# A change to a kernel

A Trainium2 kernel in raw Bass. Each change is traced through the code before it is run; then its result is given, and at the end why.

## The inputs

From the reference program:

~~~python
kernel_name = 'mk_flamingo_gated_d1_seqx_r2_3d3e7c'
~~~

The reference program's inputs, by name, type and shape:

~~~text
x: float32 [8, 224, 1024]
ctx_2048: float32 [8, 750, 1024]
g_xattn: float32 [1]
g_ffn: float32 [1]
L0_xattn_Wq: float32 [1024, 1024]
L0_xattn_Wk: float32 [1024, 1024]
L0_xattn_Wv: float32 [1024, 1024]
L0_ffn_w1: float32 [2816, 1024]
L0_ffn_w2: float32 [2816, 1024]
L0_ffn_w3: float32 [1024, 2816]
~~~

## The kernel

This version passes the check below. Parts that the changes do not touch are left out, as marked.

~~~python
from contextlib import ExitStack
import concourse.bass as bass
from concourse import mybir
ALU = mybir.AluOpType
ACT = mybir.ActivationFunctionType
AX_X = mybir.AxisListType.X
F32 = mybir.dt.float32
F32R = mybir.dt.float32r
F16 = mybir.dt.float16
BF16 = mybir.dt.bfloat16
P = 128
B, S, D = 8, 224, 1024
SK = 750
NH, DH = 32, 32
F = 2816
KC = D // P
TOK = B * S
NT = TOK // P
KT, KW = 6, 125
G, HG = 4, 8
GC = HG * DH
U = G * B
NQ = 4 * KT
VW = 3 * DH + 1
SHIFT = 7
LAG = 3
OLAG = SHIFT + LAG + 6
NP = HG // 2
HD2 = 2 * DH
LNLAG = 3
QCOLS = (slice(0, P), slice(S - P, S))
QSAVED = ((0, P), (2 * P - S, P))
LT = 112
NL = TOK // LT
FJ = F // P
CH = ((0, 512), (512, 512), (1024, 512), (1536, 256))
MP = 2 * P
NM = TOK // MP
WPAIRS = 3 * FJ // 2
LN_EPS, RMS_EPS, Q_EPS = 1e-5, 1e-6, 1e-8
SCALE = float(DH) ** -0.5
ROOT = float(DH) ** 0.5
LN128 = 4.852030263919617
def wait(eng, sem, n):
    if not isinstance(n, int) or n > 0:
        eng.wait_ge(sem, n)
def flamingo_kernel(nc, x_d, ctx_d, wq_d, wkv_d, wffn_d, gates_d, out_d):
    qst_d = nc.dram_tensor("q_pairs", [G, NP, P, TOK], F16, kind="Internal").ap()
    att_d = nc.dram_tensor("attention", [U, S, GC], F32, kind="Internal").ap()
    cn_d = nc.dram_tensor("x1_normalised", [TOK, 2, D], F16, kind="Internal").ap()
    x1_d = nc.dram_tensor("x_after_attention", [TOK, D], F32, kind="Internal").ap()
    hid_d = nc.dram_tensor("hidden", [P, FJ, 2, TOK], F16, kind="Internal").ap()
    top = ExitStack()
    def sem(name):
        return top.enter_context(nc.semaphore(name))
    def sb(scope, name, shape, dt):
        return scope.enter_context(nc.sbuf_tensor(name, shape, dt))
    with top:
# ... lines 59 to 61 left out
        mhalf = sb(top, "mhalf", [P, 16], F32)
        mone = sb(top, "mone", [P, HG], F32)
        lneps = sb(top, "lneps", [P, 1], F32)
        rmseps = sb(top, "rmseps", [P, 16], F32)
# ... lines 66 to 69 left out
        thr = sb(top, "thr", [P, 3, 3], F32)
        oraw = sb(top, "oraw", [P, 2, 2, HG, VW], F32)
        osum = sb(top, "osum", [P, HG, DH], F32)
        oinv = sb(top, "oinv", [P, HG], F32)
        oatt = sb(top, "oatt", [P, 2, 2, HG, DH], F32)
        cst = sb(top, "cst", [LT, 2, 6], F32)
        cag = sb(top, "cag", [LT, 4, 2], F32)
        cve = sb(top, "cve", [LT, 1], F32)
        crs = sb(top, "crs", [LT, 4, 1], F32)
        ps = top.enter_context(nc.psum_tensor("ps", [P, 8, 512], F32))
        def bank(b, dt=F32):
            v = ps[:, b, :]
            return v if dt == F32 else v.bitcast(dt)
        ab = ExitStack()
        wkhi = sb(ab, "wkhi", [P, KC, 512], F32R)
        wklo = sb(ab, "wklo", [P, KC, 512], F32R)
        wkraw = sb(ab, "wkraw", [P, KC, 512], F32)
        pa = ExitStack()
        wqraw = sb(pa, "wqraw", [P, 4, D], F32)
        wqhi = sb(pa, "wqhi", [P, KC, D], F32R)
        wqlo = sb(pa, "wqlo", [P, KC, D], F32R)
        xraw = sb(pa, "xraw", [P, 2, D], F32)
        xn = sb(pa, "xn", [P, D], F32)
        xhi = sb(pa, "xhi", [P, 2, D], F32R)
        xlo = sb(pa, "xlo", [P, 2, D], F32R)
        qsq = sb(pa, "qsq", [P, 16, DH], F32)
        qhat = sb(pa, "qhat", [P, 16, DH], F32)
        qnat = sb(pa, "qnat", [P, 2, 16, 2, DH], F16)
        qTs = sb(pa, "qTs", [P, 2, 2 * NP, P], F16)
        bst = sb(pa, "bst", [P, 2, 6], F32)
        bag = sb(pa, "bag", [P, 2, 2], F32)
        vep = sb(pa, "vep", [P, 1], F32)
        xrs = sb(pa, "xrs", [P, 2, 1], F32)
        qss = sb(pa, "qss", [P, 16], F32)
        qms = sb(pa, "qms", [P, 16], F32)
        qrs = sb(pa, "qrs", [P, 16], F32)
        pa.close()
        pb = ExitStack()
        craw = sb(pb, "craw", [P, 3, KC, KW], F32)
        chi = sb(pb, "chi", [P, 2, KC, KW], F32R)
        clo = sb(pb, "clo", [P, 2, KC, KW], F32R)
        kst = sb(pb, "kst", [P, 2, HG, SK], F16)
        val = sb(pb, "val", [P, 2, KT, HG, VW], BF16)
        qT = sb(pb, "qT", [P, 2, HG, S], F16)
        pf = sb(pb, "pf", [P, 6, 2 * S], F32)
        phi = sb(pb, "phi", [P, 6, 2, S], F16)
        plo = sb(pb, "plo", [P, 6, 2, S], F16)
        ksq = sb(pb, "ksq", [P, HG, DH], F32)
        khat = sb(pb, "khat", [P, HG, DH], F32)
        knat = sb(pb, "knat", [P, 2, HG, 2, DH], F16)
        vres = sb(pb, "vres", [P, HG, DH], F32)
        kss = sb(pb, "kss", [P, HG], F32)
        kms = sb(pb, "kms", [P, HG], F32)
        krs = sb(pb, "krs", [P, HG], F32)
        kpair = sb(pb, "kpair", [P, 2, NP, SK], F16)
        gbuf = sb(pb, "gbuf", [P, 2, 2, D], F32)
        pb.close()
        ab.close()
        def ln_slot_memory(scope, n):
            return (sb(scope, f"cx{n}", [LT, D], F32), sb(scope, f"ca{n}", [LT, D], F32),
                    sb(scope, f"cn{n}", [LT, 2, D], F16))
        ln_mem = {2: ln_slot_memory(top, 2), 3: ln_slot_memory(top, 3)}
        early = ExitStack()
        ln_mem[1] = ln_slot_memory(early, 1)
        ln_mem[0] = ln_slot_memory(early, 0)
        early.close()
        w3q = sb(top, "w3q", [P, FJ, D], BF16)
        pc = ExitStack()
        xnTh = sb(pc, "xnTh", [P, KC, TOK], F16)
# ... lines 139 to 177 left out
        v3_ready = sem("v3_ready")
# ... lines 179 to 200 left out
        def tiles_of_x(eng, step):
            for i in range(NT):
                step(i, i % 2, i if i >= NT - 2 else False)
        def units(eng, unit, group=None):
            for u in range(U):
                if group and u % B == 0:
                    group(u // B)
                unit(u, u % 2, min(u, 2), u % B, u // B, u >= (G - 1) * B + LNLAG)
            unit(U, 0, U, None, None, False)
            unit(U + 1, 1, U + 1, None, None, False)
        def projects(k):
            return k < U
        def attends(k, r, lag):
            return (k >= 2 or (k == 1 and r >= lag)) and k <= U or (k == U + 1 and r < lag)
        def behind(k, t, n):
            if k == 0:
                return t >= n
            return k < U or (k == U and t < n)
        LN_FIRST = {10: 2, 11: 4, 12: 7, 13: 8}
        LN_SLOT = {10: 2, 11: 3, 12: 1, 13: 0, 14: 2, 15: 3}
        def ln_tiles(u, k, t, ln, stage):
            after = {"add": 0, "stats": 1, "norm": 2, "low": 2 if ln else 3}[stage]
            if ln:
                i = 2 * (u - (G - 1) * B - LNLAG)
                return [i + h for h in range(2) if t - 3 * h == after]
            return [i for i, n in LN_FIRST.items() if k >= U and n == (k - U) * KT + t - after]
        def ln_slot(i):
            return LN_SLOT.get(i, 0)
        def ln_uses(i):
            return sum(ln_slot(n) == ln_slot(i) for n in range(i))
        X_TRANSPOSED = ((0, 1, 2, 3, 4), (5, 6, 7), (8, 9, 10), (11, 12), (13,), (14, 15), (), ())
        X_OUT = (range(0, 11), range(11, 13), range(13, 16), ())
        def phase_a_over(eng):
            eng.wait_ge(qTa_ready, 2 * NT)
            eng.wait_ge(qTb_ready, 2 * NT)
        def phase_b_over(eng):
            eng.wait_ge(pv_done, NQ * U)
            eng.wait_ge(o_ready, 8 * U)
            eng.wait_ge(gall_ready, 1)
        block = top.enter_context(nc.Block())
        @block.sync
        def _(sp):
# ... lines 243 to 250 left out
            def save_q(h, i, c):
                sp.wait_ge(qTa_ready, h + 1)
                sp.wait_ge(qTb_ready, h + 1)
                for g in range(2):
                    sp.dma_start(qst_d[2 * c + g, :, :, i * P:i * P + P].rearrange("p r t -> r p t"),
                                 qTs[:, c, NP * g:NP * g + NP, :]).then_inc(q_saved[c], 16)
            def step_a(i, par, last):
                if not last:
                    sp.wait_ge(xn_ready, i + 1)
                    sp.dma_start(xraw[:, par, :], x_d[i + 2, :, :]).then_inc(x_in[par], 16)
                if not (isinstance(i, int) and i == 0):
                    save_q(2 * i - 2, i - 1, 0)
                    save_q(2 * i - 1, i - 1, 1)
            def load_ctx(T, slot, idx):
                wait(sp, clo_ready, T - 2)
                sp.dma_start(craw[:, slot, :, :], ctx_d[idx, :, :, :]).then_inc(ctx_in[slot], 16)
            tiles_of_x(sp, step_a)
            sp.wait_ge(wqlo_ready, KC)
# ... lines 269 to 274 left out
            def save_att(a, par, qts=(0, 1)):
                sp.wait_ge(att_ready, 2 * a + 1 + qts[-1])
                for qt in qts:
                    r0, r1 = QSAVED[qt]
                    q0 = QCOLS[qt].start
                    sp.dma_start(att_d[a, q0 + r0:q0 + r1, :],
                                 oatt[r0:r1, par, qt, :, :].rearrange("p h d -> p (h d)")
                                 ).then_inc(att_saved[par], 16)
            def load_w(j, s):
                for m in range(3):
                    sp.dma_start(wraw[:, 1 - s, m, :], wffn_d[m * (FJ // 2) + j, :, s, :]).then_inc(w_in[s], 16)
            def ln_load(i):
# ... lines 287 to 289 left out
                else:
                    sp.wait_ge(kv_ready, KT * U)
                sp.wait_ge(att_saved[b % 2], 32 * (((G - 1) * B + b) // 2 + 1) - (16 if i == NL - 2 else 0))
                wait(sp, ln_saved[s], 32 * ln_uses(i))
                cx, ca, _ = ln_mem[s]
# ... lines 295 to 299 left out
            def ln_save(i):
                s = ln_slot(i)
                _, ca, cn = ln_mem[s]
                sp.wait_ge(cnl_ready, i + 1)
                sp.dma_start(x1_d[i * LT:i * LT + LT, :], ca[:, :]).then_inc(ln_saved[s], 16)
                sp.dma_start(cn_d[i * LT:i * LT + LT, :, :], cn[:, :, :]).then_inc(ln_saved[s], 16)
            def stack_k(v, part):
                t0, t1 = ((0, 4), (4, KT))[part]
                sp.wait_ge(kpair_ready, v * KT + t1)
                if v >= 2:
                    sp.wait_ge(s_ready, (v - 1) * NQ)
                for i in range(2):
                    for s in range(2):
                        sp.dma_start(kst[HD2 * i:HD2 * i + HD2, v % 2, s:HG:2, KW * t0:KW * t1],
                                     kpair[HD2 * s:HD2 * s + HD2, v % 2, :, KW * t0:KW * t1]
                                     ).then_inc(kst_in[v % 2][part], 16)
            def unit_b(u, par, k, b, g, ln):
                if projects(k):
                    for t in range(KT):
# ... lines 319 to 322 left out
                        if t == 4 and k >= 1:
                            stack_k(u - 1, 1)
                        if t == KT - 1:
                            if k >= 2:
                                sp.wait_ge(s_ready, (u - 1) * NQ)
                            for i in range(4):
                                for s in range(2):
                                    r0 = HD2 * s + DH * (i // 2)
                                    sp.dma_start(qT[DH * i:DH * i + DH, par, s:HG:2, :],
                                                 qst_d[g, :, r0:r0 + DH, b * S:b * S + S].rearrange("p r t -> r p t")
                                                 ).then_inc(q_in[par], 16)
# ... lines 334 to 341 left out
                            if k >= 2:
                                sp.wait_ge(gsum_ready, u * 2 - 2)
                            sp.dma_start(gbuf[:, par, :, :], wffn_d[u, :, :, :]).then_inc(gw_in[par], 16)
                if k == U:
                    load_ctx(U * KT, 0, 0)
                    stack_k(U - 1, 0)
                    sp.wait_ge(gsum_ready, 2 * U - 2)
                    sp.dma_start(gbuf[:, 0, :, :], wffn_d[U, :, :, :]).then_inc(gw_in[0], 16)
                if k == U:
                    save_att(U - 3, 1)
                    stack_k(U - 1, 1)
                    for i in (10, 11):
                        ln_load(i)
                    ln_save(9)
                    save_att(U - 2, 0)
                    for i in (12, 13):
                        ln_load(i)
                    sp.wait_ge(gsum_ready, 2 * WPAIRS)
                    for i in range(2):
                        for h in range(2):
                            sp.wait_ge(kst_in[i][h], 64 * (U // 2))
                    load_w(0, 0)
                    ln_save(10)
                    ln_save(11)
            def prefetch_w(g):
                sp.wait_ge(wklo_ready, KC * g)
                sp.dma_start(wkraw[:, :, :], wkv_d[g, :, :, :]).then_inc(wk_in, 16)
            for u in range(U):
                g = u // B
                unit_b(u, u % 2, min(u, 2), u % B, g, u >= (G - 1) * B + LNLAG)
                if u == 0 or (u % B == 1 and 0 < g < G - 1):
                    prefetch_w(g + 1)
            unit_b(U, 0, U, None, None, False)
            unit_b(U + 1, 1, U + 1, None, None, False)
            phase_b_over(sp)
            def load_stage(i):
                s = ln_slot(i)
                sp.wait_ge(ln_saved[s], 32 * (ln_uses(i) + 1))
                wait(sp, cnT_ready, i - 3)
                sp.dma_start(stage[:, i % 4, :, :], cn_d[i * LT:i * LT + LT, :, :]).then_inc(stage_in[i % 4], 16)
            for i in range(4):
                load_stage(i)
            load_stage(4)
# ... lines 385 to 401 left out
            def load_hid(m, par):
                sp.dma_start(hid[par][:, :, :, :], hid_d[:, :, :, bass.ds(m * MP, MP)]).then_inc(hid_in[par], 16)
            def save_hid(j, s, last=False):
                for c, (c0, n) in enumerate(CH):
                    if last and c == 1:
                        sp.wait_ge(hid_saved[0], 32 * FJ - 16)
                        sp.wait_ge(wquant_ready, 3 * FJ)
                        sp.wait_ge(h_ready, 4 * (FJ - 1))
                        load_hid(0, 0)
                    sp.wait_ge(hl_ready, j * 4 + (c + 1))
                    sp.dma_start(hid_d[:, j, :, c0:c0 + n], hh[:, c % 2, :, 0:n]).then_inc(hid_saved[c % 2], 16)
            for pair in range(1, FJ // 2):
                for s in range(2):
# ... lines 415 to 421 left out
            def load_x1(m, tt):
                sp.dma_start(x1b[:, tt, :], x1_d[bass.ds(m * MP + tt * P, P), :]).then_inc(x1_in[tt], 16)
            def save_out(m, tt):
                sp.wait_ge(ob_ready, m * 2 + tt + 1)
                sp.dma_start(out_d[bass.ds(m * MP + tt * P, P), :], ob[:, tt, :]).then_inc(out_saved[tt], 16)
# ... lines 427 to 429 left out
            def step_d(m, par, more_x1, more_hid):
                if more_hid:
                    sp.wait_ge(y_ready, m * 2 + 2)
                    load_hid(m + 2, par)
                for tt in range(2):
                    save_out(m, tt)
                    if more_x1:
                        load_x1(m + 1, tt)
# ... lines 438 to 459 left out
            def x_rstd(i, par):
                pool.wait_ge(mv_ready, i + 1)
                wait(pool, xrs_ready, i)
                pool.tensor_tensor(vep[:, :], bag[:, par, 1:2], lneps[:, :], ALU.add).then_inc(vep_ready, 1)
                pool.wait_ge(vep_ready, i + 1)
                wait(pool, xn_ready, i - 1)
                pool.tensor_tensor(xrs[:, par, :], vep[:, :], mhalf[:, 0:1], ALU.pow).then_inc(xrs_ready, 1)
            def q_rstd(h):
                pool.wait_ge(qss_ready, h + 1)
                wait(pool, qrs_ready, h)
                pool.tensor_tensor(qms[:, :], qss[:, :], rmseps[:, :], ALU.add).then_inc(qms_ready, 1)
                pool.wait_ge(qms_ready, h + 1)
                wait(pool, qhat_ready, h)
                pool.tensor_tensor(qrs[:, :], qms[:, :], mhalf[:, :], ALU.pow).then_inc(qrs_ready, 1)
            x_rstd(0, 0)
            x_rstd(1, 1)
            def step_a(i, par, last):
                q_rstd(2 * i)
                q_rstd(2 * i + 1)
                if not last:
                    x_rstd(i + 2, par)
            tiles_of_x(pool, step_a)
            phase_a_over(pool)
            def k_rstd(T):
                pool.wait_ge(kss_ready, T + 1)
                wait(pool, krs_ready, T)
                pool.tensor_tensor(kms[0:KW, :], kss[0:KW, :], rmseps[0:KW, 0:HG], ALU.add
                                   ).then_inc(kms_ready, 1)
                pool.wait_ge(kms_ready, T + 1)
                wait(pool, khat_ready, T)
                pool.tensor_tensor(krs[0:KW, :], kms[0:KW, :], mhalf[0:KW, 0:HG], ALU.pow
                                   ).then_inc(krs_ready, 1)
# ... lines 492 to 513 left out
            def ln_add(i):
                s = ln_slot(i)
                cx, ca, _ = ln_mem[s]
                pool.wait_ge(lx_in[s], 80 * (ln_uses(i) + 1))
                pool.tensor_tensor(ca[:, :], ca[:, :], cx[:, :], ALU.add).then_inc(x1_ready, 1)
            def ln_rstd(i):
                s = ln_slot(i)
                pool.wait_ge(lmv_ready, i + 1)
                wait(pool, lrs_ready, i)
                pool.tensor_tensor(cve[:, :], cag[:, s, 1:2], lneps[0:LT, :], ALU.add).then_inc(lve_ready, 1)
                pool.wait_ge(lve_ready, i + 1)
                pool.tensor_tensor(crs[:, s, :], cve[:, :], mhalf[0:LT, 0:1], ALU.pow).then_inc(lrs_ready, 1)
            def ln_low(i):
                cx, _, cn = ln_mem[ln_slot(i)]
                pool.wait_ge(cnh_ready, i + 1)
                pool.tensor_tensor(cn[:, 1, :], cx[:, :], cn[:, 0, :], ALU.subtract).then_inc(cnl_ready, 1)
            def unit_b(u, par, k, b, g, ln):
                for t in range(KT):
                    if behind(k, t, 1):
                        k_rstd(u * KT + (t - 1))
                    if k >= 2 and t in (3, 4):
                        attend_out(u - 2, par, t - 3)
                    for i in ln_tiles(u, k, t, ln, "low"):
                        ln_low(i)
                    for i in ln_tiles(u, k, t, ln, "add"):
                        ln_add(i)
                    for i in ln_tiles(u, k, t, ln, "stats"):
                        ln_rstd(i)
# ... lines 542 to 550 left out
        def _(act):
            act.wait_ge(gates_in, 16)
            act.activation(tanhs[:, :], gates[:, :], ACT.Tanh).then_inc(tanh_ready, 1)
            def x_high(i, par):
                act.wait_ge(xT_ready, i + 1)
                wait(act, q_ready, 2 * (i - 1))
                act.activation(xhi[:, par, :], ps[:, 0:2, :].rearrange("p b n -> p (b n)"), ACT.Copy
                               ).then_inc(xhi_ready, 1)
# ... lines 559 to 562 left out
            def w_high(g, kcs=range(KC)):
                act.wait_ge(wk_in, g * 16 + 16)
                if g:
                    act.wait_ge(kv_ready, g * (B * KT))
                for kc in kcs:
                    act.activation(wkhi[:, kc, :], wkraw[:, kc, :], ACT.Copy).then_inc(wkhi_ready, 1)
            def half(h, c):
                b = 2 + c
                act.wait_ge(q_ready, h + 1)
                wait(act, qss_ready, h)
                act.activation(qsq[:, :, :], bank(b).rearrange("p (h d) -> p h d", d=DH), ACT.Square
                               ).then_inc(qsq_ready, 1)
            def half_high(h, c):
                act.wait_ge(qhat_ready, h + 1)
                wait(act, qT_ready, h - 1)
                act.activation(qnat[:, c, :, 0, :], qhat[:, :, :], ACT.Copy).then_inc(qhi_ready, 1)
            def half_out(h, i, c):
                act.wait_ge(qT_ready, h + 1)
                if not isinstance(i, int) or i > 0:
                    act.wait_ge(q_saved[c], i * 32)
                act.activation(qTs[:, c, 0:NP, :], bank(4 + 2 * c, F16).rearrange("p (h n) -> p h n", n=P)[:, 0:NP, :],
                               ACT.Copy).then_inc(qTa_ready, 1)
# ... lines 585 to 598 left out
            for c in range(2):
                half_out(2 * NT - 2 + c, NT - 1, c)
            phase_a_over(act)
            def ln_high(i):
                cx, _, cn = ln_mem[ln_slot(i)]
                act.wait_ge(cn_ready, i + 1)
                act.activation(cn[:, 0, :], cx[:, :], ACT.Copy).then_inc(cnh_ready, 1)
            def ctx_high(T, par, slot, use):
                act.wait_ge(ctx_in[slot], use)
                wait(act, kv_ready, T - 1)
                act.activation(chi[:, par, :, :], craw[:, slot, :, :], ACT.Copy).then_inc(chi_ready, 1)
            ctx_high(0, 0, 0, 16)
            def group_b(g):
                if not (isinstance(g, int) and g == 0):
                    w_high(g)
            def unit_b(u, par, k, b, g, ln):
                for r in range(NQ):
                    t, j = r // 4, r % 4
                    Tb = u * KT + (t - 1)
                    pt = (par * KT + t - 1) % 2
                    vt = (t - 1) % KT
                    vp = par if t >= 1 else 1 - par
                    def value_high():
                        wait(act, pv_done, (u - 1) * NQ - 2 if t == 1 else (u - 1) * NQ if t > 1
                             else (u - 2) * NQ)
                        act.activation(val[0:KW, vp, vt, :, DH:2 * DH],
                                       bank(pt)[0:KW, GC:2 * GC].rearrange("p (h d) -> p h d", d=DH),
                                       ACT.Copy).then_inc(v1_ready, 1)
                    if j == 0 and behind(k, t, 1):
                        act.wait_ge(kv_ready, Tb + 1)
                        wait(act, kss_ready, Tb)
                        act.activation(ksq[0:KW, :, :],
                                       bank(pt)[0:KW, 0:GC].rearrange("p (h d) -> p h d", d=DH), ACT.Square
                                       ).then_inc(ksq_ready, 1)
                        if t != 1:
                            value_high()
                    if j == 1 and projects(k):
                        tn = par * KT + t + 1
                        slot = tn % 3
                        uses = (u - par) * 32 + 16 * (tn // 3 + 1)
                        ctx_high(u * KT + (t + 1), tn % 2, slot, uses)
                    if j == 3 and behind(k, t, 1):
                        act.wait_ge(vres_ready, Tb + 1)
                        act.activation(val[0:KW, vp, vt, :, 2 * DH:3 * DH], vres[0:KW, :, :], ACT.Copy
                                       ).then_inc(v2_ready, 1)
                        act.wait_ge(khat_ready, Tb + 1)
                        wait(act, kT_ready, Tb - 1)
                        act.activation(knat[0:KW, pt, :, 0, :], khat[0:KW, :, :], ACT.Copy).then_inc(khi_ready, 1)
                    if (r - OLAG) % 6 == 0 and attends(k, r, OLAG):
                        w = (r - OLAG) // 6
                        pr, op = (w % 4), (par if w < 0 else 1 - par)
                        act.wait_ge(pv_done, (u - 1) * NQ + 6 * w + 6)
                        if w == 0:
                            wait(act, att_ready, (u - 2) * 2)
                        for qt in range(2):
                            c0 = 2 * VW * qt
                            act.activation(oraw[:, op, qt, 2 * pr:2 * pr + 2, :],
                                           bank(6 + pr % 2)[:, c0:c0 + 2 * VW].rearrange(
                                               "p (h d) -> p h d", d=VW), ACT.Copy).then_inc(o_ready, 1)
                    if attends(k, r, SHIFT + 1):
                        e = r - SHIFT - 1
                        R = (u - 1) * NQ + e
                        act.wait_ge(p_ready, R + 1)
                        if not (k == 1 and e < 6):
                            act.wait_ge(pv_done, R - 5)
                        act.activation(phi[0:KW, e % 6, :, :],
                                       pf[0:KW, e % 6, :].rearrange("p (t n) -> p t n", t=2), ACT.Copy
                                       ).then_inc(phi_ready, 1)
                    if attends(k, r, SHIFT):
                        e = r - SHIFT
                        R = (u - 1) * NQ + e
# ... lines 670 to 681 left out
            def x_out(i):
                act.wait_ge(cnT_ready, i + 1)
                act.activation(xnTh[:, :, i * LT:i * LT + LT],
                               bank(4 + 2 * (i % 2), F16).rearrange("p (k n) -> p k n", n=P)[:, :, 0:LT],
                               ACT.Copy).then_inc(xnTh_ready, 1)
# ... lines 687 to 705 left out
        def _(dve):
            def x_norm(i, par):
                dve.wait_ge(x_in[par], (i - par) * 8 + 16)
                wait(dve, mv_ready, i)
                wait(dve, xn_ready, i - 1)
                for c in range(2):
                    dve.bn_stats(bst[:, c, :], xraw[:, par, 512 * c:512 * c + 512])
                dve.drain()
                dve.bn_aggr(bag[:, par, :], bst[:, :, :]).then_inc(mv_ready, 1)
            def x_norm2(i, par):
                dve.wait_ge(xrs_ready, i + 1)
                wait(dve, xT_ready, i)
                dve.tensor_scalar(xn[:, :], xraw[:, par, :], bag[:, par, 0:1], xrs[:, par, :], ALU.subtract,
                                  ALU.mult).then_inc(xn_ready, 1)
            def x_low(i, par):
                dve.wait_ge(xhi_ready, i + 1)
                dve.tensor_tensor(xlo[:, par, :], ps[:, 0:2, :].rearrange("p b n -> p (b n)"),
                                  xhi[:, par, :].bitcast(F32), ALU.subtract).then_inc(xlo_ready, 1)
# ... lines 724 to 732 left out
            def w_low(g, kcs=range(KC)):
                for kc in kcs:
                    dve.wait_ge(wkhi_ready, g * KC + (kc + 1))
                    dve.tensor_tensor(wklo[:, kc, :], wkraw[:, kc, :], wkhi[:, kc, :].bitcast(F32),
                                      ALU.subtract).then_inc(wklo_ready, 1)
            def half_sums(h):
                dve.wait_ge(qsq_ready, h + 1)
                wait(dve, qrs_ready, h)
                dve.tensor_reduce(qss[:, :], qsq[:, :, :], AX_X, ALU.add).then_inc(qss_ready, 1)
            def half_norm(h, c):
                dve.wait_ge(qrs_ready, h + 1)
                wait(dve, qlo_ready, h)
                dve.scalar_tensor_tensor(out=qhat[:, :, :], in0=bank(2 + c).rearrange("p (h d) -> p h d", d=DH),
                                         scalar=ROOT, in1=qrs[:, :].unsqueeze(2).to_broadcast([P, 16, DH]),
                                         op0=ALU.mult, op1=ALU.mult).then_inc(qhat_ready, 1)
            def half_low(h, c):
                dve.wait_ge(qhi_ready, h + 1)
                dve.tensor_tensor(qnat[:, c, :, 1, :], qhat[:, :, :], qnat[:, c, :, 0, :], ALU.subtract
                                  ).then_inc(qlo_ready, 1)
            def half_out(h, i, c):
                dve.wait_ge(qT_ready, h + 1)
                if not isinstance(i, int) or i > 0:
                    dve.wait_ge(q_saved[c], i * 32)
                dve.tensor_copy(qTs[:, c, NP:2 * NP, :],
                                bank(5 + 2 * c, F16).rearrange("p (h n) -> p h n", n=P)[:, 0:NP, :]
                                ).then_inc(qTb_ready, 1)
# ... lines 759 to 781 left out
            phase_a_over(dve)
            dve.memset(val[:, :, :, :, 3 * DH:VW], 1.0).then_inc(v3_ready, 1)
            def ln_stats(i):
                s = ln_slot(i)
                ca = ln_mem[s][1]
                dve.wait_ge(x1_ready, i + 1)
                wait(dve, lmv_ready, i)
                for c in range(2):
                    dve.bn_stats(cst[:, c, :], ca[:, 512 * c:512 * c + 512])
                dve.drain()
                dve.bn_aggr(cag[:, s, :], cst[:, :, :]).then_inc(lmv_ready, 1)
            def ln_norm(i):
                s = ln_slot(i)
                cx, ca, _ = ln_mem[s]
                dve.wait_ge(lrs_ready, i + 1)
                dve.tensor_scalar(cx[:, :], ca[:, :], cag[:, s, 0:1], crs[:, s, :], ALU.subtract, ALU.mult
                                  ).then_inc(cn_ready, 1)
            def ctx_low(T, par, slot):
                dve.wait_ge(chi_ready, T + 1)
                dve.tensor_tensor(clo[:, par, :, :], craw[:, slot, :, :], chi[:, par, :, :].bitcast(F32),
                                  ALU.subtract).then_inc(clo_ready, 1)
            ctx_low(0, 0, 0)
            def group_b(g):
                if not (isinstance(g, int) and g == 0):
                    w_low(g)
            def quantise(j, pair, s, ms=range(3)):
                dve.wait_ge(w_in[s], pair * 48 + 48)
                for m in ms:
# ... lines 810 to 814 left out
                    if m < 2:
                        if m == 0:
                            wait(dve, h_ready, (j - 1) * 4)
                        dst = w12q[:, s, m, :, :].rearrange("p k n -> p (k n)")
                    else:
                        if isinstance(j, int) and j == 0:
                            for n in (12, 13):
                                dve.wait_ge(ln_saved[ln_slot(n)], 32 * (ln_uses(n) + 1))
                        dst = w3q[:, j, :]
                    dve.scalar_tensor_tensor(out=dst, in0=wraw[:, 1 - s, m, :], scalar=thr[:, 1, m:m + 1],
                                             in1=wneg[:, :], op0=ALU.is_gt, op1=ALU.subtract
                                             ).then_inc(wquant_ready, 1)
            def weight_sums():
                dve.wait_ge(gsum_ready, 2 * WPAIRS)
                dve.tensor_reduce(gmat[:, :], gsum[:, :].rearrange("p (m n) -> p m n", m=3), AX_X, ALU.add
                                  ).then_inc(gmat_ready, 1)
            def thresholds():
                dve.wait_ge(gall_ready, 1)
                dve.tensor_scalar(thr[:, 0, :], bank(0)[:, 0:3], 1.0 / (F * D), Q_EPS, ALU.mult, ALU.add
                                  ).then_inc(thr_step, 1)
                dve.wait_ge(thr_step, 1)
                dve.tensor_scalar(thr[:, 1, :], thr[:, 0, :], 0.5, None, ALU.mult).then_inc(thr_step, 1)
                dve.tensor_scalar(thr[:, 2, :], thr[:, 0, :], -0.5, None, ALU.mult).then_inc(thr_step, 1)
                dve.wait_ge(thr_step, 3)
            def unit_b(u, par, k, b, g, ln):
                for r in range(NQ):
                    t, j = r // 4, r % 4
                    Tb = u * KT + (t - 1)
                    pt = (par * KT + t - 1) % 2
                    vt = (t - 1) % KT
                    vp = par if t >= 1 else 1 - par
                    if k == U and r == 20:
                        weight_sums()
                    if k == U + 1 and r == 4:
                        thresholds()
                    if k == U + 1 and r == 6:
                        quantise(0, 0, 0, (0, 1))
                    if j == 0 and behind(k, t, 2):
                        dve.wait_ge(khi_ready, Tb)
                        dve.tensor_tensor(knat[0:KW, 1 - pt, :, 1, :], khat[0:KW, :, :],
                                          knat[0:KW, 1 - pt, :, 0, :], ALU.subtract).then_inc(klo_ready, 1)
                    if j == 0 and behind(k, t, 1):
                        dve.wait_ge(ksq_ready, Tb + 1)
                        wait(dve, krs_ready, Tb)
                        dve.tensor_reduce(kss[0:KW, :], ksq[0:KW, :, :], AX_X, ALU.add).then_inc(kss_ready, 1)
                    if j == (2 if t == 1 else 1) and behind(k, t, 1):
                        dve.wait_ge(v1_ready, Tb + 1)
                        if k or t > 1:
                            dve.wait_ge(v3_ready, Tb + 1)
                        dve.tensor_tensor(vres[0:KW, :, :],
                                          bank(pt)[0:KW, GC:2 * GC].rearrange("p (h d) -> p h d", d=DH),
                                          val[0:KW, vp, vt, :, DH:2 * DH], ALU.subtract
                                          ).then_inc(vres_ready, 1)
                    if j == 1 and projects(k):
                        tn = par * KT + t + 1
                        ctx_low(u * KT + (t + 1), tn % 2, tn % 3)
                    if j == 2 and behind(k, t, 1):
                        dve.wait_ge(krs_ready, Tb + 1)
                        wait(dve, klo_ready, Tb)
                        dve.scalar_tensor_tensor(
                            out=khat[0:KW, :, :], in0=bank(pt)[0:KW, 0:GC].rearrange("p (h d) -> p h d", d=DH),
                            scalar=ROOT, in1=krs[0:KW, :].unsqueeze(2).to_broadcast([KW, HG, DH]),
                            op0=ALU.mult, op1=ALU.mult).then_inc(khat_ready, 1)
                    if j == 2 and behind(k, t, 2):
                        tt = (t - 2) % KT
                        kp = par if t >= 2 else 1 - par
                        v = u if t >= 2 else u - 1
                        dve.wait_ge(kT_ready, Tb)
                        wait(dve, kst_in[kp][tt // 4], 64 * (v // 2))
# ... lines 884 to 886 left out
                    if j == 3 and behind(k, t, 1):
                        dve.wait_ge(v2_ready, Tb + 1)
                        dve.tensor_tensor(val[0:KW, vp, vt, :, 0:DH], vres[0:KW, :, :],
                                          val[0:KW, vp, vt, :, 2 * DH:3 * DH], ALU.subtract
                                          ).then_inc(v3_ready, 1)
                    if r in (7, 15) and k <= U:
                        a = r // 8
# ... lines 894 to 897 left out
                    if attends(k, r, SHIFT + 1):
                        e = r - SHIFT - 1
                        dve.wait_ge(phi_ready, (u - 1) * NQ + e + 1)
                        dve.tensor_tensor(plo[0:KW, e % 6, :, :],
                                          pf[0:KW, e % 6, :].rearrange("p (t n) -> p t n", t=2),
                                          phi[0:KW, e % 6, :, :], ALU.subtract).then_inc(plo_ready, 1)
                    if j == (0 if ln else 2):
                        for i in ln_tiles(u, k, t, ln, "stats"):
# ... lines 906 to 912 left out
            def x_out(i):
                dve.wait_ge(cnT_ready, i + 1)
                dve.tensor_copy(xnTl[:, :, i * LT:i * LT + LT],
                                bank(5 + 2 * (i % 2), F16).rearrange("p (k n) -> p k n", n=P)[:, :, 0:LT]
                                ).then_inc(xnTl_ready, 1)
# ... lines 918 to 950 left out
            def result(m, par, first):
                for tt in range(2):
                    dve.wait_ge(y_ready, m * 2 + tt + 1)
                    dve.wait_ge(x1_in[tt], m * 16 + 16)
                    if not first:
                        dve.wait_ge(out_saved[tt], m * 16)
                    b0 = 4 * par + 2 * tt
                    dve.scalar_tensor_tensor(out=ob[:, tt, :], in0=ps[:, b0:b0 + 2, :].rearrange("p b n -> p (b n)"),
                                             scalar=tanhs[:, 1:2], in1=x1b[:, tt, :], op0=ALU.mult,
                                             op1=ALU.add).then_inc(ob_ready, 1)
# ... lines 961 to 965 left out
        def _(pe):
            pe.wait_ge(consts_ready, 7)
            def x_transpose(i):
                pe.wait_ge(xn_ready, i + 1)
                wait(pe, xlo_ready, i)
                for kc in range(KC):
                    mm = pe.transpose(ps[:, kc // 4, (kc % 4) * P:(kc % 4) * P + P],
                                      xn[:, kc * P:kc * P + P], ident[:, :])
                mm.then_inc(xT_ready, 1)
            def q_half(h, i, par, c, first):
                pe.wait_ge(xlo_ready, i + 1)
                wait(pe, qhat_ready, h - 1)
                for kc in range(KC):
                    if first:
                        pe.wait_ge(wqlo_ready, kc + 1)
                    cols = slice(512 * c, 512 * c + 512)
                    for n, (a, w) in enumerate(((xhi, wqhi), (xhi, wqlo), (xlo, wqhi))):
                        mm = pe.matmul(bank(2 + c), a[:, par, kc * P:kc * P + P], w[:, kc, cols],
                                       start=(kc == 0 and n == 0), stop=(kc == KC - 1 and n == 2))
                mm.then_inc(q_ready, 1)
            def q_stack(h, c):
                pe.wait_ge(qlo_ready, h + 1)
                wait(pe, qTa_ready, h - 1)
                wait(pe, qTb_ready, h - 1)
                for n in range(2 * NP):
                    b = 4 + 2 * c + n // NP
                    mm = pe.transpose(bank(b, F16)[:, (n % NP) * P:(n % NP) * P + P],
                                      qnat[:, c, 2 * n:2 * n + 2, :, :].rearrange("p h a d -> p (h a d)"), identh[:, :])
                mm.then_inc(qT_ready, 1)
            x_transpose(0)
            def step_a(i, par, last):
                first = isinstance(i, int) and i == 0
                for c in range(2):
                    q_half(2 * i + c, i, par, c, first and c == 0)
                    if not first:
                        q_stack(2 * i - 2 + c, c)
                    if c == 0 and (not last or last == NT - 2):
                        x_transpose(i + 1)
# ... lines 1004 to 1006 left out
            phase_a_over(pe)
            pe.wait_ge(v3_ready, 1)
            def unit_b(u, par, k, b, g, ln):
                for r in range(NQ):
                    t, j = r // 4, r % 4
                    T = u * KT + t
                    pt = (par * KT + t) % 2
                    if k == U + 1 and r == 0:
                        pe.wait_ge(gmat_ready, 1)
                        pe.matmul(bank(0)[:, 0:3], ones[:, :], gmat[:, :], start=True, stop=True
                                  ).then_inc(gall_ready, 1)
                    if projects(k):
# ... lines 1019 to 1023 left out
                        for kc in (2 * j, 2 * j + 1):
                            if t == 0 and par == 0 and (k == 0 or not (isinstance(g, int) and g == 0)) and not ln:
                                pe.wait_ge(wklo_ready, g * KC + (kc + 1))
                            for n, (a, w) in enumerate(((chi, wkhi), (chi, wklo), (clo, wkhi))):
                                mm = pe.matmul(bank(pt)[0:KW, :], a[:, pt, kc, :], w[:, kc, :],
                                               start=(kc == 0 and n == 0), stop=(kc == KC - 1 and n == 2))
                        if j == 3:
                            mm.then_inc(kv_ready, 1)
                    if attends(k, r, SHIFT):
                        e = r - SHIFT
                        ap = 1 - par if e >= 0 else par
                        hd, c = (e % NQ) // 3, e % 3
                        R = (u - 1) * NQ + e
                        if e in (0, 2):
                            pe.wait_ge(kst_in[ap][e // 2], 64 * ((u - 1) // 2 + 1))
                        if e == 0:
                            pe.wait_ge(q_in[ap], 128 * ((u - 1) // 2 + 1))
                        if not (k == 1 and e < 3):
                            pe.wait_ge(p_ready, R - 2)
                        for n in range(2):
                            kt = 2 * c + n
                            mm = pe.matmul(bank(3 + e % 3)[0:KW, S * n:S * n + S],
                                           kst[:, ap, hd, KW * kt:KW * kt + KW], qT[:, ap, hd, :],
                                           start=True, stop=True)
                        mm.then_inc(s_ready, 1)
                    if attends(k, r, SHIFT + LAG):
                        e = r - SHIFT - LAG
                        ap = 1 - par if e >= 0 else par
                        hd, c = (e % NQ) // 3, e % 3
                        R = (u - 1) * NQ + e
                        sl = e % 6
                        pair = hd // 2
                        if e == 0:
                            pe.wait_ge(v3_ready, u * KT + 1)
                        if e % 6 == 0 and not (k == 1 and e < 12):
                            pe.wait_ge(o_ready, (u - 1) * 8 + 2 * (e // 6) - 2)
                        pe.wait_ge(plo_ready, R + 1)
                        for qt, q in enumerate(QCOLS):
                            c0 = 2 * VW * qt + VW * (hd % 2)
                            o = bank(6 + pair % 2)
                            for n in range(2):
                                kt = 2 * c + n
                                mm = pe.matmul(o[:, c0:c0 + VW], phi[0:KW, sl, n, q], val[0:KW, ap, kt, hd, :],
                                               start=(e % 6 == 0 and qt == 0 and n == 0), stop=False,
                                               skip_group_check=True)
                                mm = pe.matmul(o[:, c0 + DH:c0 + VW], plo[0:KW, sl, n, q],
                                               val[0:KW, ap, kt, hd, DH:VW], start=False,
                                               stop=(e % 6 == 5 and n == 1), skip_group_check=True)
                        mm.then_inc(pv_done, 1)
                    if j == 1 and behind(k, t, 2):
                        pn = pt
                        pe.wait_ge(klo_ready, T - 1)
                        wait(pe, kpair_ready, T - 2)
                        for h in range(NP):
                            mm = pe.transpose(bank(2, F16)[:, h * P:h * P + KW],
                                              knat[0:KW, pn, 2 * h:2 * h + 2, :, :].rearrange("p h a d -> p (h a d)"),
                                              identh[0:KW, 0:KW])
                        mm.then_inc(kT_ready, 1)
            units(pe, unit_b)
            phase_b_over(pe)
            def xn_transpose(i):
                pe.wait_ge(stage_in[i % 4], 16 * (i // 4 + 1))
                wait(pe, xnTh_ready, i - 1)
                wait(pe, xnTl_ready, i - 1)
                for part in range(2):
                    for kc in range(KC):
                        mm = pe.transpose(bank(4 + 2 * (i % 2) + part, F16)[:, kc * P:kc * P + LT],
                                          stage[:, i % 4, part, kc * P:kc * P + P], identh[0:LT, 0:LT])
                mm.then_inc(cnT_ready, 1)
            for i in X_TRANSPOSED[0]:
                xn_transpose(i)
            def hidden(j, s, first):
                if first:
                    pe.wait_ge(thr_step, 3)
                pe.wait_ge(wquant_ready, j * 3 + 2)
                for c, (c0, n) in enumerate(CH):
                    if first:
                        pe.wait_ge(xnTh_ready, -(-(c0 + n) // LT))
                        pe.wait_ge(xnTl_ready, -(-(c0 + n) // LT))
                    if not (first and c < 2):
                        pe.wait_ge(hf_ready, j * 4 + c - 1)
                    for m in range(2):
                        o = bank(2 * m + c % 2)[:, 0:n]
                        for kc in range(KC):
                            for part, xt in enumerate((xnTh, xnTl)):
                                mm = pe.matmul(o, w12q[:, s, m, kc, :], xt[:, kc, c0:c0 + n],
                                               start=(kc == 0 and part == 0), stop=(kc == KC - 1 and part == 1))
                        if first and m == 0:
                            for i in X_TRANSPOSED[2 * c + 1]:
                                xn_transpose(i)
                    mm.then_inc(h_ready, 1)
                    if first and c < 3:
                        for i in X_TRANSPOSED[2 * c + 2]:
# ... lines 1117 to 1124 left out
            def result(m, par, first):
                pe.wait_ge(hid_in[par], (m - par) * 8 + 16)
                for tt in range(2):
                    if not first:
                        pe.wait_ge(ob_ready, m * 2 + tt - 3)
                    for c in range(2):
                        for j in range(FJ):
                            for part in range(2):
                                mm = pe.matmul(bank(4 * par + 2 * tt + c),
                                               hid[par][:, j, part, P * tt:P * tt + P],
                                               w3q[:, j, 512 * c:512 * c + 512],
                                               start=(j == 0 and part == 0), stop=(j == FJ - 1 and part == 1))
                    mm.then_inc(y_ready, 1)
            result(0, 0, True)
            result(1, 1, True)
# ... lines 1140 to 1143 left out
def kernel(x, ctx_2048, g_xattn, g_ffn, L0_xattn_Wq, L0_xattn_Wk, L0_xattn_Wv, L0_ffn_w1, L0_ffn_w2, L0_ffn_w3):
# ... lines 1145 to 1147 left out
    def c(a):
        return np.ascontiguousarray(a)
# ... lines 1150 to 1164 left out
    args = [nc.dram_tensor(n, a.shape, F32, kind="ExternalInput").ap() for n, a in arrays.items()]
    out = nc.dram_tensor("out", (TOK, D), F32, kind="ExternalOutput").ap()
# ... lines 1167 to 1170 left out
~~~

## The check

Each version is built for the chip and then run in the instruction-level simulator with its race detector on. The run must end, and the outputs must be finite and agree with the reference within bounds. A version can fail by a data race, a semaphore race, a deadlock, NaN or inf, wrong values, a read of memory that it has not written, or a refusal by the build. The simulator fills memory that was never written with NaN and refuses most reads of bytes that still belong to an earlier tile.

## Change 1, to the kernel above

~~~diff
--- before.py
+++ after.py
@@ -22,7 +22,7 @@
 U = G * B
 NQ = 4 * KT
 VW = 3 * DH + 1
-SHIFT = 7
+SHIFT = 8
 LAG = 3
 OLAG = SHIFT + LAG + 6
 NP = HG // 2
~~~

### Trace

1. The single hunk changes `SHIFT` from 7 to 8, so `OLAG = SHIFT + LAG + 6` goes from 16 to 17. It moves, in rounds `r` of `unit_b`: the score matmuls and exp (`e = r - 8`, banks 3 to 5), `phi`/`plo` (`e = r - 9`), the PV matmuls (`e = r - 11`, banks 6 and 7, reading `val`), and the `oraw` copies. Semaphores touched include `s_ready`, `p_ready`, `phi_ready`, `plo_ready`, `pv_done`, `o_ready`, `v3_ready`, `att_ready`. No shape changes.

2. Totals. `attends` covers `r >= lag` in unit 1, all rounds in units 2 to U, and `r < lag` in unit U+1: 24 per unit for any lag below 24. `phase_b_over` still reaches `NQ * U` and `8 * U`.

3. `oraw` copies. `(r - 17) % 6 == 0` gives r = 5, 11, 17, 23 with w = -2, -1, 0, 1 (before: 4, 10, 16, 22). At w = 0 ACT waits for `pv_done` covering e = 0..5; PE issues e = 5 at r = 16. PE at e = 12 (r = 23) waits `o_ready >= (u-1)*8 + 2`, given at ACT r = 17. At e = 0 (r = 11) PE waits `(u-1)*8 - 2`, given by w = -2 at r = 5. No cycle forms.

4. When does PE finish reading `val` of unit u-2? In unit u, negative e uses `ap = par`. The last block e = -1 (hd = 23 // 3 = 7, c = 2, kt = 4, 5) now sits at r = 10, earlier r = 9. It lifts `pv_done` to `(u-1)*NQ`. Blocks e = -3 (c = 0, kt 0, 1) and e = -2 (c = 1, kt 2, 3) sit at r = 8 and r = 9.

5. ACT overwrites the same slot `val[.., vp = par, vt = t-1]` in `value_high`. For t = 1: `wait(act, pv_done, (u - 1) * NQ - 2 ...)`, met by e = -3, now at PE r = 8. The t = 1 call is skipped by `if t != 1` and must stand in lines 670 to 681, which are left out; its round is not visible. DVE consumes it at `j == (2 if t == 1 else 1)`, r = 6: `dve.wait_ge(v1_ready, Tb + 1)`, unchanged by the diff. So DVE r = 6 now depends on PE r = 8, earlier on PE r = 7.

6. Does PE's path to the PV block at r = 8 need DVE past r = 6? PV at r = 7 is e = -4 and waits `plo_ready >= R + 1`. DVE issues `plo` for e at r = e + 9, so e = -4 at DVE r = 5 and e = -3 at DVE r = 6. Before the change `plo` e = -3 stood at DVE r = 5 (e + 8), ahead of the r = 6 wait.

7. Order inside DVE r = 6 (t = 1, j = 2), as printed: first the `vres` block with `dve.wait_ge(v1_ready, Tb + 1)`, then `khat`, then `kpair`, and only later `if attends(k, r, SHIFT + 1)` with the `plo` subtract. The wait blocks the DVE stream, so `plo` e = -3 is issued only after `v1_ready` reaches `u*6 + 1`.

8. Numbers for u = 2 (k = 2), the first unit with a live wait. At u = 1 the value is `0*24 - 2 < 0` and `wait` skips it; u = 0 likewise.
 - DVE r = 6: Tb = 12, waits `v1_ready >= 13`.
 - `v1_ready` counts one per projected tile; the 13th is tile 12, ACT's t = 1 call in unit 2, which waits `pv_done >= 24 - 2 = 22`.
 - `pv_done` counts: unit 1 gives r = 11..23, 13 increments (R = 0..12); unit 2 r = 0..7 gives R = 13..20, total 21. The 22nd is R = 21 (e = -3) at r = 8.
 - That block has `pe.wait_ge(plo_ready, R + 1)` = 22.
 - `plo_ready`: unit 1 r = 9..23 gives 15; unit 2 r = 0..5 gives 21. The 22nd is at DVE r = 6, behind the wait for 13.
 The cycle DVE → ACT → PE → DVE is closed, on every schedule.

9. Cross-check with SHIFT = 7: `plo_ready` has 16 from unit 1 (r = 8..23) and 22 after r = 5, so PE's R = 21 at r = 7 runs, `pv_done` reaches 22 and DVE passes. The old constant had no slack, which agrees with the late placement for t = 1. The position of the unseen call does not alter the cycle, since the wait sits inside `value_high`, the only printed increment of `v1_ready`.

10. Remaining places. For t = 2, ACT at r = 8 waits `pv_done >= (u-1)*NQ` (e = -1), which needs `phi` e = -1; that copy now sits at ACT r = 8 after `value_high`. A second cycle, reached later than the first. Before the stall, the `pf`/`phi` ring waits (`R - 5`) and the wait for the score banks 3 to 5 (`R - 2`) are relative to e and keep their meaning; `kst_in` (at e = 0 and 2), `q_in` and `v3_ready >= u*KT + 1` waits (at e = 0) only move later. The exp lines, `attend_out` and parts of PE `unit_b` are left out.

11. Weighing: the cycle of step 8 is certain at unit 2, round 6, and step 10 holds a second one behind it. No unordered access in units 0 and 1 shows in the printed lines, and the build sees no new shape or operand. The forecast is a deadlock.

Verdict before the run: it deadlocks (chance of passing: 2 in 100).

### Result

The version deadlocked.

~~~text
DeadlockException: Deadlock detected!
simulate(): machine quiescent with 6 timeline(s) still parked — deadlock:
  Core 0: DVE waits for ACT, ACT waits for PE, PE waits for DVE.
  Core 0: DVE is stuck at I-13363 (EventSemaphore, just before kernel.py:864): v1_ready (Sem157) is 12 and must be >= 13. ACT I-4766 (Activation, kernel.py:624) would add 1, but ACT is stuck at it; 179 more instructions would add to it.
  Core 0: ACT is stuck at I-4766 (Activation, kernel.py:624): pv_done (Sem165) is 21 and must be >= 22. PE I-21127 (Matmult, kernel.py:1069) would add 1, but comes 17 instructions after I-21107, where PE is stuck; 746 more instructions would add to it.
  Core 0: PE is stuck at I-21107 (EventSemaphore, just before kernel.py:1028): khat_ready (Sem152) is 12 and must be >= 13. DVE I-13367 (TensorScalarPtr, kernel.py:874) would add 1, but comes 3 instructions after I-13363, where DVE is stuck; 179 more instructions would add to it.
  Core 0: PL is stuck at I-2314 (EventSemaphore, just before kernel.py:486): kss_ready (Sem149) is 13 and must be >= 14. DVE I-13382 (TensorReduce, kernel.py:859) would add 1, but comes 11 instructions after I-13363, where DVE is stuck; 178 more instructions would add to it.
  Core 0: SP is stuck at I-276 (DMACopy, kernel.py:313): kpair_ready (Sem156) is 11 and must be >= 12. DVE I-13369 (TensorCopy, kernel.py:884) would add 1, but comes 4 instructions after I-13363, where DVE is stuck; 180 more instructions would add to it.
~~~

## Why change 1 failed

Another version passed the same check. Against the failing version (the hunks that bear on the fault; one other is left out):

~~~diff
--- before.py
+++ after.py
@@ -105,15 +105,15 @@
         qrs = sb(pa, "qrs", [P, 16], F32)
         pa.close()
         pb = ExitStack()
-        craw = sb(pb, "craw", [P, 3, KC, KW], F32)
-        chi = sb(pb, "chi", [P, 2, KC, KW], F32R)
-        clo = sb(pb, "clo", [P, 2, KC, KW], F32R)
         kst = sb(pb, "kst", [P, 2, HG, SK], F16)
-        val = sb(pb, "val", [P, 2, KT, HG, VW], BF16)
+        val = sb(pb, "val", [P, 3, KT, HG, VW], BF16)
         qT = sb(pb, "qT", [P, 2, HG, S], F16)
         pf = sb(pb, "pf", [P, 6, 2 * S], F32)
         phi = sb(pb, "phi", [P, 6, 2, S], F16)
         plo = sb(pb, "plo", [P, 6, 2, S], F16)
+        craw = sb(pb, "craw", [P, 3, KC, KW], F32)
+        chi = sb(pb, "chi", [P, 2, KC, KW], F32R)
+        clo = sb(pb, "clo", [P, 2, KC, KW], F32R)
         ksq = sb(pb, "ksq", [P, HG, DH], F32)
         khat = sb(pb, "khat", [P, HG, DH], F32)
         knat = sb(pb, "knat", [P, 2, HG, 2, DH], F16)
@@ -617,10 +618,10 @@
                     Tb = u * KT + (t - 1)
                     pt = (par * KT + t - 1) % 2
                     vt = (t - 1) % KT
-                    vp = par if t >= 1 else 1 - par
+                    vu = u if t >= 1 else u - 1
+                    vp = vu % 3
                     def value_high():
-                        wait(act, pv_done, (u - 1) * NQ - 2 if t == 1 else (u - 1) * NQ if t > 1
-                             else (u - 2) * NQ)
+                        wait(act, pv_done, (vu - 2) * NQ)
                         act.activation(val[0:KW, vp, vt, :, DH:2 * DH],
                                        bank(pt)[0:KW, GC:2 * GC].rearrange("p (h d) -> p h d", d=DH),
                                        ACT.Copy).then_inc(v1_ready, 1)
@@ -842,7 +843,8 @@
                     Tb = u * KT + (t - 1)
                     pt = (par * KT + t - 1) % 2
                     vt = (t - 1) % KT
-                    vp = par if t >= 1 else 1 - par
+                    vu = u if t >= 1 else u - 1
+                    vp = vu % 3
                     if k == U and r == 20:
                         weight_sums()
                     if k == U + 1 and r == 4:
@@ -1051,6 +1053,7 @@
                         ap = 1 - par if e >= 0 else par
                         hd, c = (e % NQ) // 3, e % 3
                         R = (u - 1) * NQ + e
+                        vp = (u - 1 if e >= 0 else u - 2) % 3
                         sl = e % 6
                         pair = hd // 2
                         if e == 0:
@@ -1063,11 +1066,11 @@
                             o = bank(6 + pair % 2)
                             for n in range(2):
                                 kt = 2 * c + n
-                                mm = pe.matmul(o[:, c0:c0 + VW], phi[0:KW, sl, n, q], val[0:KW, ap, kt, hd, :],
+                                mm = pe.matmul(o[:, c0:c0 + VW], phi[0:KW, sl, n, q], val[0:KW, vp, kt, hd, :],
                                                start=(e % 6 == 0 and qt == 0 and n == 0), stop=False,
                                                skip_group_check=True)
                                 mm = pe.matmul(o[:, c0 + DH:c0 + VW], plo[0:KW, sl, n, q],
-                                               val[0:KW, ap, kt, hd, DH:VW], start=False,
+                                               val[0:KW, vp, kt, hd, DH:VW], start=False,
                                                stop=(e % 6 == 5 and n == 1), skip_group_check=True)
                         mm.then_inc(pv_done, 1)
                     if j == 1 and behind(k, t, 2):
~~~

`SHIFT = 8` moves the PV block e = -3 (R = 21 in unit 2), which gives the 22nd `pv_done`, from PE round 7 to round 8.

- DVE at r = 6 waits `v1_ready >= 13` before it writes `khat` for tile 12.
- ACT's `value_high` for t = 1 supplies that increment, but waits for `(u - 1) * NQ - 2` = 22. The count is 13 + 8 = 21.
- PE round 8 opens with the projection of tile 14 and, per the message, waits `khat_ready >= 13`. That wait is in left-out lines and likely guards `bank(0)`, shared with tile 12.

The rule comes from the code: a wait blocks everything behind it in that engine's stream. With `SHIFT = 7` the block ran in round 7, ahead of that wait.

The passing version gives `val` three slots, indexed `vu % 3` on ACT and DVE and by the matching `vp` on PE. ACT waits only for `(vu - 2) * NQ`, the end of unit vu-3's reads, met a unit earlier. This cures the cycle and still orders the overwrite.

A chip would hang too (not run): the Trainium skill's "Debugging Trainium Hangs" names unsatisfiable semaphore waits as a cause.

The trace in hindsight. The forecast was right. Steps 5 and 8 decided it, and the message confirms their counts: `v1_ready` 12 against 13, `pv_done` 21 against 22. 

Steps 6 to 8 closed the PE-to-DVE edge through `plo_ready` (21 against 22). That edge holds in the code, but PE never reached it: it parked earlier in round 8 on `khat_ready`, a wait in left-out lines. Step 5 inferred the unseen t = 1 call, and the message shows ACT stuck in it. Step 10's second cycle (t = 2, `phi` e = -1 behind `value_high`) was not run. The passing version lacks it, since the wait becomes `(vu - 2) * NQ`.

To carry over. When a constant shifts one pipeline stage by a round in hand-synchronised engine streams, find each wait whose value or round does not use that constant, locate the round of the increment that now meets it, and list every wait standing before that increment on its engine.
